# A change to a kernel

A Trainium2 kernel in Tile. Each change is traced through the code before it is run; then its result is given, and at the end why.

## The inputs

From the reference program:

~~~python
kernel_name = 'mk_metaformer_d2_conv_nhwc96_c025c0'
~~~

The reference program's inputs, by name, type and shape:

~~~text
x: float32 [8, 128, 128, 96]
L0_conv_w1: float32 [192, 96]
L0_conv_soa1_scale: float32 [1]
L0_conv_soa1_bias: float32 [1]
L0_conv_cw0: float32 [16, 9, 192, 2]
L0_conv_cw1: float32 [8, 4, 192, 2]
L0_conv_cw2: float32 [24, 13, 192, 2]
L0_conv_sp_w: float32 [48, 96]
L0_conv_bn_gamma: float32 [48]
L0_conv_bn_beta: float32 [48]
L0_conv_bn_mean: float32 [48]
L0_conv_bn_var: float32 [48]
L0_conv_fc1: float32 [36, 144]
L0_conv_mlp_scale: float32 [1]
L0_conv_mlp_bias: float32 [1]
L0_conv_fc2: float32 [576, 36]
L0_conv_w2: float32 [96, 192]
L0_ffn_W1: float32 [384, 96]
L0_ffn_b1: float32 [384]
L0_ffn_W2: float32 [96, 384]
L0_ffn_b2: float32 [96]
L1_conv_W_in: float32 [384, 96]
L1_conv_conv_w: float32 [192, 1, 3, 3]
L1_conv_conv_b: float32 [192]
L1_conv_x_proj_weight: float32 [2, 38, 192]
L1_conv_dt_projs_weight: float32 [2, 192, 6]
L1_conv_dt_projs_bias: float32 [2, 192]
L1_conv_A_logs: float32 [384, 16]
L1_conv_Ds: float32 [384]
L1_conv_W_out: float32 [96, 192]
L1_ffn_W1: float32 [384, 96]
L1_ffn_b1: float32 [384]
L1_ffn_W2: float32 [96, 384]
L1_ffn_b2: float32 [96]
~~~

## The kernel

This version passes the check below. Parts that the changes do not touch are left out, as marked.

~~~python
from contextlib import ExitStack
import concourse.bass as bass
import concourse.tile as tile
from concourse import mybir
from concourse.bass import ds
from concourse.masks import make_identity
from concourse._compat import with_exitstack
F32 = mybir.dt.float32
F16 = mybir.dt.float16
BF16 = mybir.dt.bfloat16
F8 = mybir.dt.float8e5
AF = mybir.ActivationFunctionType
ALU = mybir.AluOpType
PSUM = bass.MemoryType.PSUM
# ... lines 15 to 17 left out
M = 192
NS = 3
CWH = (16, 8, 24)
CWW = (9, 4, 13)
ROW = (0, 16, 24)
SC, RH = 48, 36
KW = 65
FF = 384
NST = 16
NR = 6
TC = 1024
NCH = L // TC
HB = TC // W
# ... lines 31 to 131 left out
def norm_steps(nc, pool, at, src, dst, dtype, eps, mhalf, total=None):
# ... lines 133 to 137 left out
    def centre(g, st):
        st["ln_d"] = pool.tile(wide, F32, tag="ln_d", name="ln_d", bufs=4)
        nc.vector.scalar_tensor_tensor(
            st["ln_d"], st["ln_s"].to_broadcast(wide), -1.0 / C, st[src], ALU.mult, ALU.add
# ... lines 142 to 152 left out
    def result(g, st):
        st[dst] = pool.tile(wide, dtype, tag=dst, name=dst)
        nc.vector.tensor_tensor(
            st[dst], st["ln_d"], st["ln_r"].to_broadcast(wide), ALU.mult, saturate=False
        )
    return list(zip(at, (total or sums, centre, square, var, scale, result)))
class Ffn:
    def __init__(self, nc, cpool, lpool, name, w1t, b1, w2t, b2, ident8, mhalf):
# ... lines 161 to 163 left out
        self.w1 = cpool.tile([C, FF], F8, name=f"{name}_w1")
        nc.vector.tensor_copy(self.w1, w1f, saturate=False)
# ... lines 166 to 176 left out
        nc.sync.dma_start(b2f, row(b2, 128))
        b28 = lpool.tile([128, C], F8, name=f"{name}_b28")
        nc.vector.tensor_copy(b28, b2f, saturate=False)
        self.b2 = cpool.tile([128, 1, C], F32, name=f"{name}_b2")
        nc.vector.tensor_copy(self.b2[:, 0, :], b28)
    def steps(self, pool, ring, at, src, dst, total=None):
# ... lines 183 to 187 left out
            for j in range(TG):
                nc.tensor.matmul(
                    pt[:, j * 128 : (j + 1) * 128],
                    st["ff_xq"][:, j, :],
                    self.ident8,
                    start=True,
                    stop=True,
                )
        def turned(g, st):
            st["ff_xt"] = pool.tile([C, nt], F8, tag="ff_xt", name="ff_xt")
            nc.scalar.activation(st["ff_xt"], st["ff_pt"], AF.Copy, saturate=False)
            st["ff_hq"] = pool.tile([128, nk, nt], F8, tag="ff_hq", name="ff_hq")
        def hidden(k):
            def f(g, st):
                st["ff_ph", k] = ring([128, nt])
                nc.tensor.matmul(
                    st["ff_ph", k],
                    self.w1[:, k * 128 : (k + 1) * 128],
                    st["ff_xt"],
                    start=True,
                    stop=True,
                )
            return f
        def half(k):
            def f(g, st):
                st["ff_h1", k] = pool.tile([128, nt], F16, tag="ff_h1", name="ff_h1", bufs=4)
                nc.scalar.copy(st["ff_h1", k], st["ff_ph", k])
            return f
        def relu(k):
            def f(g, st):
                st["ff_h2", k] = pool.tile([128, nt], F16, tag="ff_h2", name="ff_h2", bufs=4)
                if k == 0:
                    nc.scalar.activation(
                        st["ff_h2", k], st["ff_h1", k], AF.Relu, bias=self.b1[:, k : k + 1]
                    )
                else:
                    nc.vector.tensor_scalar(
                        st["ff_h2", k], st["ff_h1", k], self.b1[:, k : k + 1], 0.0, ALU.add, ALU.max
                    )
            return f
        def round8(k):
            def f(g, st):
                nc.vector.tensor_copy(st["ff_hq"][:, k, :], st["ff_h2", k], saturate=False)
            return f
        def second(g, st):
            py = st["ff_py"] = ring([128, TG, C])
            for j in range(TG):
                for k in range(nk):
                    nc.tensor.matmul(
                        py[:, j, :],
                        st["ff_hq"][:, k, j * 128 : (j + 1) * 128],
                        self.w2[:, k, :],
                        start=(k == 0),
                        stop=(k == nk - 1),
                    )
        def half2(g, st):
            st["ff_y1"] = pool.tile([128, TG, C], F16, tag="ff_y1", name="ff_y1")
            nc.scalar.copy(st["ff_y1"], st["ff_py"])
        def bias2(g, st):
            st["ff_y2"] = pool.tile([128, TG, C], F16, tag="ff_y2", name="ff_y2")
            nc.gpsimd.tensor_tensor(
                st["ff_y2"], st["ff_y1"], self.b2.to_broadcast([128, TG, C]), ALU.add
            )
        def add(g, st):
            st["ff_x"] = pool.tile([128, TG, C + 1], F32, tag=dst, name=dst, bufs=3)
            st[dst] = st["ff_x"][:, :, 0:C]
            nc.gpsimd.tensor_tensor(st[dst], st[src], st["ff_y2"], ALU.add)
        return norm_steps(nc, pool, at["norm"], src, "ff_xq", F8, 1e-5, self.mhalf, total) + [
            (at["turn"], turn),
            (at["turned"], turned),
            *((at["hidden"][k], hidden(k)) for k in range(nk)),
            *((at["half"][k], half(k)) for k in range(nk)),
            *((at["relu"][k], relu(k)) for k in range(nk)),
            *((at["round8"][k], round8(k)) for k in range(nk)),
            (at["second"], second),
            (at["half2"], half2),
            (at["bias2"], bias2),
            (at["add"], add),
        ]
class Upsample:
    def __init__(self, ctx, tc, p):
        self.nc = nc = tc.nc
        one = ctx.enter_context(tc.tile_pool(name="up1", bufs=1))
        self.two = ctx.enter_context(tc.tile_pool(name="up2", bufs=3))
        self.psum = ctx.enter_context(tc.tile_pool(name="upp", bufs=4, space=PSUM))
        cw = one.tile([96, 32, M * 2], F32, name="cw")
        nc.vector.memset(cw[:, 0:16], 0.0)
        nc.gpsimd.memset(cw[:, 16:32], 0.0)
        self.rw = one.tile([96, KW], F32, name="rw")
        nc.sync.dma_start(self.rw, p.rwt)
        for s, src in enumerate((p.cw0, p.cw1, p.cw2)):
            nc.sync.dma_start(cw[32 * s : 32 * s + CWW[s], 0 : CWH[s], :], src)
        self.cw = cw.rearrange("p h (m c) -> p h m c", c=2)
        self.z = one.tile([128, (HB + 1) * W], F32, name="z")
        nc.gpsimd.memset(self.z, 0.0)
    def zero_rows(self, xcd):
        for b in range(B):
            for c in (slice(0, 128), slice(128, M)):
                n = c.stop - c.start
                self.nc.sync.dma_start(xcd[b, c, 0, :], self.z[:n, 0:W])
                yield
                self.nc.sync.dma_start(
                    xcd[b, c, H + 1 : XROWS, :], self.z[:n, :].rearrange("p (h w) -> p h w", w=W)
                )
                yield
    def run(self, tall, xcd):
        nc, G = self.nc, 3
        fills = self.zero_rows(xcd)
        rest = tall[48:64].rearrange("h m k -> (h m k)").rearrange("(p x) -> p x", p=128)
        n = rest.shape[1] // 3
        for i in range(3):
            nc.sync.dma_start(rest[:, i * n : (i + 1) * n], self.z[:, 0:n])
        for g in range(M // G):
            ps = self.psum.tile([96, G, 2, KW], F32, tag="up", name="up")
            for i in range(G):
                for c in range(2):
                    for s in range(NS):
                        q = slice(32 * s, 32 * s + CWW[s])
                        nc.tensor.matmul(
                            ps[32 * s : 32 * s + 32, i, c, :],
                            self.cw[q, :, g * G + i, c],
                            self.rw[q, :],
                            start=True,
                            stop=True,
                        )
            t = self.two.tile([96, G, 2 * KW], F32, tag="upt", name="upt")
            nc.scalar.copy(t, ps.rearrange("p g c k -> p g (c k)"))
            for s in range(NS):
                nc.sync.dma_start(
                    tall[ROW[s] : ROW[s] + CWH[s], g * G : (g + 1) * G, :],
                    t[32 * s : 32 * s + CWH[s]],
                )
            if g % 2 == 1:
                next(fills, None)
        for _ in fills:
            pass
def layer0(tc, p, tall, x2d, xcd, zsd):
    nc = tc.nc
    with ExitStack() as ctx:
        cp = ctx.enter_context(tc.tile_pool(name="l0c", bufs=1))
        gp = ctx.enter_context(tc.tile_pool(name="l0g", bufs=1))
        up = ExitStack()
        upsample = Upsample(up, tc, p)
        def ring(shape):
            return psum.tile(shape, F32, tag="ring", name="ring")
        ident = cp.tile([128, 128], F32, name="ident")
        make_identity(nc, ident)
        ident8 = cp.tile([128, 128], F8, name="ident8")
        nc.vector.tensor_copy(ident8, ident, saturate=False)
        mhalf = cp.tile([128, TG, 1], F32, name="mhalf")
        nc.vector.memset(mhalf, -0.5)
        def load(name, src, shape):
            t = cp.tile(shape, F32, name=name)
            nc.sync.dma_start(t, src)
            return t
        cos = load("cos", p.cos, [128, 128])
        sin = load("sin", p.sin, [128, 128])
        fw = load("fw", p.fw, [128, 2 * KW])
        fh = load("fh", p.fh, [128, 2, 128])
        iw = load("iw", p.iw, [128, 128])
        rht = load("rht", p.rht, [128, 128])
        smask = load("smask", p.smask, [128, NS])
        w1 = load("w1", p.w1t, [C, M])
        w2 = cp.tile([C, 2, C + 1], F32, name="w2")
        nc.sync.dma_start(w2[:, :, 0:C], p.w2t.rearrange("(k p) c -> p k c", p=C))
        nc.vector.reduce_sum(w2[:, :, C : C + 1], w2[:, :, 0:C], axis=mybir.AxisListType.X)
        spw = cp.tile([C, 64], F32, name="spw")
        nc.vector.memset(spw, 0.0)
        nc.sync.dma_start(spw[:, 0:SC], p.spt)
        fc1a = load("fc1a", p.fc1t[0:C, :], [C, RH])
        fc1b = cp.tile([128, RH], F32, name="fc1b")
        nc.vector.memset(fc1b, 0.0)
        for r in range(2):
            nc.sync.dma_start(fc1b[64 * r : 64 * r + SC, :], p.fc1t[C : C + SC, :])
        fc2 = load("fc2", p.fc2t, [RH, NS * M])
        win = load("win", p.wint, [C, 4 * C])
        s1 = load("s1", row(p.soa1_scale, 128), [128, 1])
        s1b = load("s1b", row(p.soa1_bias, 128), [128, 1])
        ms = load("ms", row(p.mlp_scale, RH), [RH, 1])
        mb = load("mb", row(p.mlp_bias, RH), [RH, 1])
        def load2(name, src):
            t = cp.tile([128, 1], F32, name=name)
            nc.vector.memset(t, 0.0)
            for r in range(2):
                nc.sync.dma_start(t[64 * r : 64 * r + SC], col(src))
            return t
        gam = load2("gam", p.bn_gamma)
        bet = load2("bet", p.bn_beta)
        bmean = load2("bmean", p.bn_mean)
        bvar = load2("bvar", p.bn_var)
        bns = cp.tile([128, 1], F32, name="bns")
        nc.vector.tensor_scalar(bns, bvar, 1e-5, None, ALU.add)
        nc.gpsimd.tensor_tensor(bns, bns, mhalf[:, 0, :], ALU.pow)
        nc.vector.tensor_tensor(bns, bns, gam, ALU.mult)
        bnb = cp.tile([128, 1], F32, name="bnb")
        nc.vector.tensor_tensor(bnb, bmean, bns, ALU.mult)
        nc.vector.tensor_tensor(bnb, bet, bnb, ALU.subtract)
        with tc.tile_pool(name="l0f", bufs=1) as lp:
            ffn = Ffn(nc, cp, lp, "f0", p.f0_w1t, p.f0_b1, p.f0_w2t, p.f0_b2, ident8, mhalf)
        upsample.run(tall, xcd)
        up.close()
        wk = ctx.enter_context(tc.tile_pool(name="l0w", bufs=2))
        psum = ctx.enter_context(tc.tile_pool(name="l0p", bufs=8, space=PSUM))
        img = cp.tile([128, H, M], F32, name="img")
        gacc = cp.tile([C, NTG], F32, name="gacc")
        sacc = cp.tile([128, NTG], F32, name="sacc")
        rsel = cp.tile([128, M // 6, 3, 1], F32, name="rsel")
        xsum = cp.tile([128, NTG, TG, 1], F32, name="xsum")
        def tokens(x, b, g):
            return x[ds(b, 1), g * TG : (g + 1) * TG, :, :].rearrange("o h w c -> w (o h) c")
        def first_steps(b, wk, at):
            def load(g, st):
                st["x"] = wk.tile([128, TG, C], F32, tag="ax", name="ax", bufs=3)
                nc.sync.dma_start(st["x"], tokens(p.x, b, g))
            def turn(g, st):
# ... lines 403 to 428 left out
            def project(jj):
                def f(g, st):
                    px = st["px", jj] = ring([128, 2, M])
                    for j in range(2):
                        h = 2 * jj + j
                        nc.tensor.matmul(
                            px[:, j, :],
                            st["xnt"][:, h * 128 : (h + 1) * 128],
                            w1,
# ... lines 438 to 451 left out
            def keep(jj):
                def f(g, st):
                    h = g * TG + 2 * jj
                    nc.vector.tensor_scalar(
# ... lines 456 to 459 left out
                        ALU.mult,
# ... lines 461 to 478 left out
        def gate_steps():
# ... lines 480 to 483 left out
            def means():
                nc.vector.reduce_sum(small("gs", [C, 1]), gacc, axis=mybir.AxisListType.X)
                nc.vector.tensor_scalar(small("gm", [C, 1]), st["gs"], 1.0 / L, None, ALU.mult)
                nc.vector.reduce_sum(small("ss", [128, 1]), sacc, axis=mybir.AxisListType.X)
                nc.vector.tensor_scalar(small("sm", [128, 1]), st["ss"], 1.0 / L, None, ALU.mult)
# ... lines 489 to 492 left out
            def hidden():
                nc.vector.tensor_scalar(small("hr", [RH, 1]), st["ph"], 0.0, None, ALU.max)
                nc.vector.scalar_tensor_tensor(
                    small("h2", [RH, 1]), st["hr"], ms, st["hr"], ALU.mult, ALU.mult
# ... lines 497 to 506 left out
            def logits(i):
                def f():
                    if i == 0:
                        small("lg", [128, NS, M])
                    nc.scalar.copy(st["lg"][:, i, :], st["pl", i])
                return f
            def largest():
# ... lines 514 to 516 left out
                for i in range(NS):
# ... lines 518 to 520 left out
            def weights():
# ... lines 522 to 526 left out
                nc.vector.tensor_scalar(mix, lg[:, 0, :], smask[:, 0:1], None, ALU.mult)
                for i in range(1, NS):
                    nc.vector.scalar_tensor_tensor(
                        mix, lg[:, i, :], smask[:, i : i + 1], mix, ALU.mult, ALU.add
                    )
                for r in range(2):
                    q = slice(64 * r, 64 * r + 64)
# ... lines 534 to 536 left out
                    nc.vector.tensor_tensor(rsel[q, :, :, 0], a, b, ALU.mult)
            return [
# ... lines 539 to 541 left out
                *((4.2 + 0.1 * i, expand(i)) for i in range(NS)),
                *((4.9 + 0.5 * i, logits(i)) for i in range(NS)),
# ... lines 544 to 547 left out
        def filter_steps(wk, at):
            G = 3
            pair = {}
            def load(g, st):
                if g % 2 == 0:
                    pair["tm", g] = wk.tile([128, G, 2 * KW], F32, tag="x0", name="tm", bufs=3)
                    for r in range(2):
                        nc.sync.dma_start(
                            pair["tm", g][64 * r : 64 * r + 64],
                            tall[:, (g + r) * G : (g + r + 1) * G, :],
                        )
            def mix(g, st):
                if g % 2 == 0:
                    pair["tr", g] = wk.tile([128, G, 2 * KW], F32, tag="axn", name="tr")
                    nc.gpsimd.tensor_tensor(
                        pair["tr", g],
                        pair["tm", g],
                        rsel[:, g // 2].to_broadcast([128, G, 2 * KW]),
                        ALU.mult,
                    )
            def resize(g, st):
                if g % 2 == 0:
                    for r in range(2):
                        q = slice(64 * r, 64 * r + 48)
                        pair["pc", g + r] = ring([128, G, 2 * KW])
# ... lines 573 to 575 left out
            def resized(g, st):
                st["cb"] = wk.tile([128, G, 2, KW], F32, tag="x1", name="cb", bufs=3)
                nc.scalar.copy(st["cb"].rearrange("p g c k -> p g (c k)"), pair["pc", g])
            def fold(g, st):
                st["fo"] = wk.tile([128, G, H], F32, tag="ln_d", name="fo", bufs=4)
                x = img[:, :, g * G : (g + 1) * G].rearrange("p h i -> p i h")
                nc.vector.tensor_copy(st["fo"][:, :, 0], x[:, :, 0])
                nc.vector.tensor_tensor(
                    st["fo"][:, :, 1:KW], x[:, :, 1:KW], x[:, :, H - 1 : KW - 2 : -1], ALU.add
                )
                nc.vector.tensor_tensor(
                    st["fo"][:, :, KW:H],
                    x[:, :, 1 : KW - 1],
                    x[:, :, H - 1 : KW - 1 : -1],
                    ALU.subtract,
                )
            def along_w(g, st):
                st["pw"] = ring([128, G, 2, KW])
                for i in range(G):
# ... lines 595 to 601 left out
            def swapped(g, st):
                st["sp"] = wk.tile([128, 2, G, KW], F32, tag="xs", name="sp")
                nc.scalar.copy(
# ... lines 605 to 607 left out
            def straight(g, st):
                nc.scalar.copy(
                    st["sp"][0:KW].rearrange("p c g k -> p g c k"), st["pw"][0:KW]
                )
            def along_h(g, st):
                st["pf"] = ring([128, 2, G, KW])
# ... lines 614 to 622 left out
            def by_real(g, st):
                st["yr"] = wk.tile([128, G, 2, KW], F32, tag="axnt", name="yr", bufs=3)
                nc.vector.tensor_tensor(
                    st["yr"],
                    st["pf"],
                    st["cb"][:, :, 0:1, :].to_broadcast([128, G, 2, KW]),
                    ALU.mult,
                )
            def by_imag(g, st):
                st["yi"] = wk.tile([128, G, 2, KW], F32, tag="sj", name="yi")
                nc.vector.tensor_tensor(
                    st["yi"],
                    st["pf"],
                    st["cb"][:, :, 1:2, :].to_broadcast([128, G, 2, KW]),
                    ALU.mult,
                )
            def real(g, st):
                st["la"] = wk.tile([128, G, 128], F32, tag="r", name="la", bufs=3)
                nc.gpsimd.tensor_tensor(
                    st["la"][:, :, 0:KW], st["yr"][:, :, 0, :], st["yi"][:, :, 1, :], ALU.subtract
                )
            def imag(g, st):
                nc.gpsimd.tensor_tensor(
                    st["la"][:, :, KW:128],
                    st["yr"][:, :, 1, 1 : KW - 1],
                    st["yi"][:, :, 0, 1 : KW - 1],
                    ALU.add,
                )
            def imag2(g, st):
                st["lb"] = wk.tile([128, G, 128], F32, tag="q", name="lb", bufs=3)
                nc.vector.scalar_tensor_tensor(
                    st["lb"][:, :, 0:KW],
# ... lines 655 to 657 left out
                    ALU.mult,
                    ALU.subtract,
                )
            def real2(g, st):
                nc.scalar.copy(st["lb"][:, :, KW:128], st["la"][:, :, 1 : KW - 1])
            def back(g, st):
                st["pz"] = ring([128, G, H])
                for i in range(G):
# ... lines 666 to 671 left out
            def keep(g, st):
                nc.scalar.copy(
                    img[:, :, g * G : (g + 1) * G].rearrange("p h i -> p i h"), st["pz"]
# ... lines 675 to 684 left out
        def token_steps(b, wk, at):
# ... lines 686 to 688 left out
            def along_w(k):
                def f(g, st):
                    st["ps", k] = ring([C, TG * 128])
                    for j in range(TG):
                        nc.tensor.matmul(
                            st["ps", k][:, j * 128 : (j + 1) * 128],
# ... lines 695 to 700 left out
            def spatial(k):
                def f(g, st):
                    if "xs" not in st:
                        st["xs"] = wk.tile([C, 2, TG * 128], F32, tag="xs", name="xs")
                    if k == 0:
                        nc.scalar.copy(st["xs"][:, 0, :], st["ps", 0])
                    else:
                        nc.vector.tensor_copy(st["xs"][:, 1, :], st["ps", 1])
# ... lines 709 to 739 left out
            def turned(g, st):
                st["xnt"] = wk.tile([C, TG * 128], F32, tag="xnt", name="xnt")
                nc.scalar.copy(st["xnt"], st["pt"])
# ... lines 743 to 754 left out
            def inner0(g, st):
                nc.scalar.copy(st["xz"][:, 0], st["pi", 0])
# ... lines 757 to 893 left out
def tile_parts(bp, t):
    if t < 2:
        return [(slice(0, 128), 2 * bp + t, slice(0, 128))]
    return [(slice(64 * q, 64 * q + 64), 2 * bp + q, slice(128, M)) for q in range(2)]
def scan_layer(tc, p, x2d, xcd, zsd, ud, yfd, dld, dud, bcd, out):
    nc = tc.nc
    HALF = TC // 2
    NG = NST // 4
    NB = M // 32
    with ExitStack() as ctx:
        cp = ctx.enter_context(tc.tile_pool(name="scc", bufs=1))
# ... lines 905 to 910 left out
        kinds = (
            [(slice(0, 128), slice(0, 128))],
            [(slice(0, 64), slice(128, M)), (slice(64, 128), slice(128, M))],
# ... lines 914 to 916 left out
        for n in range(3):
            ch = slice(64 * n, 64 * n + 64)
            for r in range(2):
                q = slice(64 * r, 64 * r + 64)
# ... lines 921 to 923 left out
        for n in range(3):
            for j in range(6):
                tap = j if j < 3 else j + 3
                nc.vector.tensor_scalar(
                    cdiag[:, n, j, :], ident, cwt[:, n, tap : tap + 1], None, ALU.mult
                )
                r, o = (1, 0) if j < 3 else (0, 1)
                q = slice(64 * r, 64 * r + 64)
                nc.vector.tensor_scalar(
# ... lines 933 to 936 left out
                    ALU.mult,
                )
        with tc.tile_pool(name="scf", bufs=1) as lp:
            ffn = Ffn(nc, cp, lp, "f1", p.f1_w1t, p.f1_b1, p.f1_w2t, p.f1_b2, ident8, None)
        wk = ctx.enter_context(tc.tile_pool(name="scw", bufs=2))
        w1 = ctx.enter_context(tc.tile_pool(name="sc1", bufs=1))
        psa = ctx.enter_context(tc.tile_pool(name="scpa", bufs=2, space=PSUM))
        ps1 = ctx.enter_context(tc.tile_pool(name="scp1", bufs=1, space=PSUM))
# ... lines 945 to 975 left out
        def scan_constants():
            nc.sync.dma_start(at, p.a_logs)
            nc.scalar.activation(at, at, AF.Exp)
            nc.vector.tensor_scalar(at, at, -1.0, None, ALU.mult)
# ... lines 980 to 988 left out
            for n in range(3):
                nc.vector.tensor_scalar(ddiag[:, n, :], ident, dsum[:, n : n + 1], None, ALU.mult)
            nc.vector.memset(wo, 0.0)
            for h in range(2):
                q = slice(64 * h, 64 * h + 64)
# ... lines 994 to 998 left out
        def halves():
            return [(i, slice(i * HALF, (i + 1) * HALF)) for i in range(2)]
        def kind(t):
            return 0 if t < 2 else 1
        def conv_steps(plan, bp, c, slots):
# ... lines 1004 to 1034 left out
            def evict(t, st, i, hs):
                def f():
                    if i == 0:
                        st["pre"] = w1.tile([128, TC], F32, tag="pre", name="pre")
# ... lines 1039 to 1051 left out
            def store(t, st):
                def f():
                    for i in range(2):
                        rows = ud[bp % 2, t, 64 * i : 64 * i + 64, c * TC : (c + 1) * TC].rearrange(
                            "d (h r w) -> r d h w", r=2, w=W
                        )
                        for r in range(2):
                            nc.sync.dma_start(
                                rows[r],
                                st["pre"][64 * r : 64 * r + 64, i * HALF : (i + 1) * HALF].rearrange(
                                    "d (h w) -> d h w", w=W
                                ),
                            )
                return f
            for t, begin in enumerate(slots):
                st = {}
                plan(begin[4], load(t, st))
                for at, (i, hs) in zip(begin[:2], halves()):
                    for n, js in enumerate(((0, 1), (2, 3), (4, 5))):
                        plan(at + n * PL["tapd"], taps(t, st, i, js))
                    plan(at + PL["cev"], evict(t, st, i, hs))
                plan(begin[2], silu(t, st))
                plan(begin[3], store(t, st))
        def prepare_steps(plan, bp, d, c, k, at0):
            V = PL["dir"][d]
            k.u, k.du, k.px = [None] * 3, [None] * 3, {}
            def load(t):
                k.u[t] = w1.tile([128, TC], F32, tag=f"u{t}", name="u")
                nc.sync.dma_start(k.u[t], ud[bp % 2, t, :, c * TC : (c + 1) * TC])
            def project(i, hs):
                def f():
                    if i == 0:
                        k.bc = w1.tile([NX, TC], F32, tag="bc", name="bc")
                    px = ps1.tile([NX, HALF], F32, tag="pp", name="px")
                    for t in range(3):
                        nc.tensor.matmul(
                            px, xpw[:, d, t, :], k.u[t][:, hs], start=(t == 0), stop=(t == 2)
                        )
                    k.px[hs.start] = px
                return f
            def projected(hs):
                nc.scalar.copy(k.bc[:, hs], k.px[hs.start])
            def store_bc():
                nc.sync.dma_start(bcd[k.s], k.bc[0 : 4 * NST])
            def delta(t, st, i, hs):
                def f():
                    pd = ps1.tile([128, HALF], F32, tag="pp", name="pd")
                    nc.tensor.matmul(
                        pd, dtw[4 * NST : NX, d, t, :], k.bc[4 * NST : NX, hs], start=True, stop=True
                    )
                    st["pd", i] = pd
                return f
            def biased(t, st, i, hs):
                if i == 0:
                    st["w"] = w1.tile([128, TC], F32, tag="w", name="w")
                bias = dtb[:, d, kind(t) : kind(t) + 1]
                nc.scalar.activation(st["w"][:, hs], st["pd", i], AF.Identity, bias=bias)
            def softplus(st):
                nc.scalar.activation(st["w"], st["w"], AF.Softplus)
                nc.scalar.preload_act_table_set("natural_log_exp_and_others")
            def store(t, st):
                nc.sync.dma_start(dld[k.s, t], st["w"])
            def mul(t, st):
                k.du[t] = w1.tile([128, TC], F32, tag=f"du{t}", name="du")
                nc.gpsimd.tensor_tensor(k.du[t], st["w"], k.u[t], ALU.mult)
            def store_du(t):
                nc.sync.dma_start(dud[k.s, t], k.du[t])
            for t, at in enumerate(V["pu"]):
                plan(at0 + at, lambda t=t: load(t))
            for i, hs in halves():
                plan(at0 + V["px"][i], project(i, hs))
                plan(at0 + V["pxe"][i], lambda hs=hs: projected(hs))
            plan(at0 + V["sbc"], store_bc)
            for t, at in zip((0, 2, 1), V["prep"]):
                st = {}
                for i, hs in halves():
                    plan(at0 + at[i], delta(t, st, i, hs))
                    plan(
                        at0 + at[i] + V["pde"],
                        lambda t=t, st=st, i=i, hs=hs: biased(t, st, i, hs),
                    )
                plan(at0 + at[2], lambda st=st: softplus(st))
                plan(at0 + at[4], lambda t=t, st=st: mul(t, st))
                plan(at0 + at[3], lambda t=t, st=st: store(t, st))
                plan(at0 + at[5], lambda t=t: store_du(t))
        def scan_steps(plan, bp, d, c, k, at0, share):
            V = PL["dir"][d]
            bt, ct = {}, {}
            def states(what, b2, j):
                lo = what * NST + b2 * NST + 4 * j
                return (
                    bcd[k.s, lo : lo + 4, :]
                    .rearrange("(o i) t -> o i t", o=1)
                    .to_broadcast([32, 4, TC])
                )
            def load_b(b2, j):
                def f():
                    x = bt[b2, j] = wk.tile([128, 2, TC], F32, tag="bt", name="bt", bufs=3)
                    for i in range(2):
                        nc.sync.dma_start(x[:, i, :], states(0, b2, j + i))
                return f
            def load_c(b2, j):
                def f():
                    x = ct[b2, j] = wk.tile([128, TC], F32, tag="ct", name="ct", bufs=5)
                    nc.sync.dma_start(x, states(2, b2, j))
                return f
            def load_delta(blk):
                t, r = blk["t"], blk["r"]
                def f():
                    blk["dl"] = wk.tile([128, TC], F32, tag="dlb", name="dlb", bufs=3)
                    nc.sync.dma_start(
                        blk["dl"],
                        dld[k.s, t, 32 * r : 32 * r + 32, :]
                        .rearrange("(d o) t -> d o t", o=1)
                        .to_broadcast([32, 4, TC]),
                    )
                return f
            def spread(blk):
                def f():
                    blk["du"] = ps1.tile([128, TC], F32, tag="dub", name="dub")
                    for i, hs in halves():
                        nc.tensor.matmul(
                            blk["du"][:, hs],
                            selx[:, blk["r"], :],
                            k.du[blk["t"]][:, hs],
                            start=True,
                            stop=True,
                        )
                return f
            def decay(blk, j, un):
                def f():
                    un["da"] = psa.tile([128, TC], F32, tag="da", name="da")
                    nc.scalar.activation(
                        un["da"], blk["dl"], AF.Exp, scale=at[:, d, blk["kb"], j : j + 1]
                    )
                return f
            def states_of(blk, j, units):
                hp = wk.tile([128, 2, TC], F32, tag="hp", name="hp", bufs=4)
                for i in range(2):
                    units[j + i]["h"] = hp[:, i, :]
                return hp
            def inject(blk, j, units):
                def f():
                    shared = blk["share"] if j == 2 else 0
                    if shared == 2:
                        return
                    hp = blk["hp"] if shared else states_of(blk, j, units)
                    n = 1 if shared else 2
                    nc.vector.tensor_tensor(
                        hp[:, 0:n, :],
                        bt[blk["b2"], j][:, 0:n, :],
                        blk["du"].rearrange("p (o t) -> p o t", o=1).to_broadcast([128, n, TC]),
                        ALU.mult,
                    )
                return f
            def fetch(blk):
                def f():
                    blk["dus"] = w1.tile([128, TC], F32, tag="dus", name="dus")
                    lo = 32 * blk["r"]
                    nc.sync.dma_start(
                        blk["dus"],
                        dud[k.s, blk["t"], lo : lo + 32, :]
                        .rearrange("(d o) t -> d o t", o=1)
                        .to_broadcast([32, 4, TC]),
                    )
                return f
            def inject_shared(blk, units):
                def f():
                    hp = blk["hp"] = states_of(blk, 2, units)
                    if blk["share"] == 2:
                        nc.gpsimd.tensor_tensor(
                            hp,
                            bt[blk["b2"], 2],
                            blk["dus"].rearrange("p (o t) -> p o t", o=1).to_broadcast([128, 2, TC]),
                            ALU.mult,
                        )
                    else:
                        nc.gpsimd.tensor_tensor(
                            hp[:, 1, :], bt[blk["b2"], 2][:, 1, :], blk["dus"], ALU.mult
                        )
                return f
            def scan(blk, j, units):
                un = units[j]
                n = (4 * blk["t"] + blk["r"]) * NG + j
                un["init"] = h0[:, d, n : n + 1]
                def f():
                    h, da = un["h"], un["da"]
                    if d == 1:
                        h, da = h[:, ::-1], da[:, ::-1]
                    nc.vector.tensor_tensor_scan(
                        h, da, h, un["init"], op0=ALU.mult, op1=ALU.add
                    )
                return f
            def keep(un):
                def f():
                    last = TC - 1 if d == 0 else 0
                    nc.scalar.copy(un["init"], un["h"][:, last : last + 1])
                return f
            def read(blk, j, un):
                def f():
                    un["hc"] = wk.tile([128, TC], F32, tag="hc", name="hc", bufs=3)
                    nc.gpsimd.tensor_tensor(un["hc"], un["h"], ct[blk["b2"], j], ALU.mult)
                return f
            def total(blk, j, un, pr):
                def f():
                    y = pr["y"]
                    for i, hs in halves():
                        q = slice(64 * i + 32 * blk["k2"], 64 * i + 32 * blk["k2"] + 32)
                        nc.tensor.matmul(
                            y[q, :],
                            sely,
                            un["hc"][:, hs],
                            start=False,
                            stop=(j == NG - 1),
                        )
                return f
            def outer(x, ch):
                return x[ch : ch + 64, c * TC : (c + 1) * TC].rearrange("d (h t) -> h d t", h=2)
            def of_batch(x, pr):
                return x[ds(bp * 2 + pr["b2"], 1), :, :].rearrange("o d t -> (o d) t")
            def load_pair(pr):
                def f():
                    yf = pr["yf"] = wk.tile([128, HALF], F32, tag="yf", name="yf")
                    if d == 0:
                        src = outer(ud[bp % 2, pr["t"]], pr["lo"])
                        for i in range(2):
                            nc.sync.dma_start(yf[64 * i : 64 * i + 64, :], src[i])
                    else:
                        nc.sync.dma_start(yf, yfd[pr["m"], :, c * HALF : (c + 1) * HALF])
                return f
            def load_z(pr):
                def f():
                    if d == 1:
                        pr["zs"] = wk.tile([128, HALF], F32, tag="zs", name="zs")
                        src = outer(of_batch(zsd, pr), pr["ch"])
                        for i in range(2):
                            nc.sync.dma_start(pr["zs"][64 * i : 64 * i + 64, :], src[i])
                return f
            def open_pair(pr):
                def f():
                    pr["y"] = ps1.tile([128, HALF], F32, tag="y", name="y")
                    w = ddiag[:, pr["ch"] // 64, :] if d == 0 else ident
                    nc.tensor.matmul(pr["y"], w, pr["yf"], start=True, stop=False)
                return f
            def close_pair(pr):
                def f():
                    pr["yo"] = wk.tile([128, HALF], F32, tag="yo", name="yo", bufs=4)
                    nc.scalar.copy(pr["yo"], pr["y"])
                return f
            def gate(pr):
                def f():
                    if d == 1:
                        nc.gpsimd.tensor_tensor(pr["yo"], pr["yo"], pr["zs"], ALU.mult)
                return f
            def store_pair(pr):
                def f():
                    if d == 0:
                        nc.sync.dma_start(yfd[pr["m"], :, c * HALF : (c + 1) * HALF], pr["yo"])
                return f
            prs = []
            pairs = [(0, 0, 0), (0, 0, 1), (0, 2, 0), (1, 2, 1), (1, 1, 0), (1, 1, 1)]
            for m, (b2, t, rr) in enumerate(pairs):
                gm = at0 + 8 * m
                pr = {"b2": b2, "ch": 64 * rr if t < 2 else 128, "m": m, "t": t, "lo": 64 * rr}
                prs.append(pr)
                if m % 3 == 0:
                    plan(gm + V["lb"][0], load_b(b2, 0))
                    plan(gm + V["lb"][1], load_b(b2, 2))
                    for j, at1 in enumerate(V["lc"]):
                        plan(gm + at1, load_c(b2, j))
                plan(gm + V["lp"], load_pair(pr))
                plan(gm + V["lz"], load_z(pr))
                plan(gm + V["open"], open_pair(pr))
                for k2 in range(2):
                    gb = gm + 4 * k2
                    r = 2 * rr + k2
                    blk = {"t": t, "r": r, "k2": k2, "b2": b2, "kb": r if t < 2 else 4 + k2}
                    blk["share"] = share[2 * m + k2]
                    plan(gb + V["ld"], load_delta(blk))
                    plan(gb + V["spread"], spread(blk))
                    units = [{} for _ in range(NG)]
                    if blk["share"]:
                        plan(gb + V["fetch"], fetch(blk))
                        plan(gb + V["ishare"], inject_shared(blk, units))
                    for j, un in enumerate(units):
                        g = gb + j
                        plan(g + V["decay"][j], decay(blk, j, un))
                        plan(g + V["keep"][j], keep(un))
                        plan(g + V["read"][j], read(blk, j, un))
                        plan(g + V["total"][j], total(blk, j, un, pr))
# ... lines 1342 to 1354 left out
        def finish_steps(plan, bp, c, prs, i, at0, x2_at, at):
            st = {}
            b2 = prs[0]["b2"]
            nt = TG * W
            nk = FF // 128
            def tokens(x):
                rows = x[ds(bp * 2 + b2, 1), c * HB : (c + 1) * HB, :, :]
# ... lines 1362 to 1365 left out
            def project():
                po = st["po"] = ps1.tile([128, 2, 2, C + 1], F32, tag="pp", name="po")
                nc.tensor.matmul(po, ident, st["x2"], start=True, stop=False)
                for r in range(2):
                    t = slice(i * 256 + r, (i + 1) * 256, 2)
# ... lines 1371 to 1380 left out
            def residual():
                st["x3"] = wk.tile([128, TG, C + 1], F32, tag="x3", name="x3", bufs=3)
                nc.scalar.copy(st["x3"], st["po"].rearrange("p h r c -> p (h r) c"))
            def mean():
                st["s"] = small("ln_s")
                nc.gpsimd.tensor_scalar(
                    st["s"], st["x3"][:, :, C : C + 1], -1.0 / C, None, ALU.mult
                )
            def var(js):
                def f():
                    if js[0] == 0:
                        st["v"] = small("ln_v")
                    for j in js:
                        sq = w1.tile([128, C], F32, tag="ln_q", name="ln_q")
# ... lines 1395 to 1402 left out
            def scale():
                nc.scalar.activation(st["v"], st["v"], AF.Ln, bias=eps, scale=1.0 / C)
                nc.scalar.activation(st["v"], st["v"], AF.Exp, scale=-0.5)
                nc.gpsimd.tensor_tensor(st["s"], st["s"], st["v"], ALU.mult)
# ... lines 1407 to 1434 left out
            def hidden(k):
                def f():
                    ph = st["ph", k] = ps1.tile([128, nt], F32, tag="pp", name="ph")
                    nc.tensor.matmul(
                        ph,
                        ffn.w1[:, k * 128 : (k + 1) * 128],
# ... lines 1441 to 1445 left out
            def half(k):
                def f():
                    st["h1", k] = wk.tile([128, nt], F16, tag="ff_h1", name="ff_h1")
                    nc.scalar.copy(st["h1", k], st["ph", k])
# ... lines 1450 to 1462 left out
                st["py"] = ps1.tile([128, TG, C], F32, tag="pp", name="py")
# ... lines 1464 to 1472 left out
            def half2():
                st["y1"] = wk.tile([128, TG, C], F16, tag="ff_h1", name="ff_y1")
                nc.scalar.copy(st["y1"], st["py"])
            def bias2():
                nc.gpsimd.tensor_tensor(
                    st["y1"], st["y1"], ffn.b2.to_broadcast([128, TG, C]), ALU.add
# ... lines 1479 to 1514 left out
        with tc.manual_schedule():
# ... lines 1516 to 1519 left out
            for bp in range(B // 2):
# ... lines 1521 to 1524 left out
                for n, (d, c) in enumerate(jobs):
# ... lines 1526 to 1530 left out
                    if d == 1:
                        for b2 in range(2):
                            for i in range(2):
                                finish_steps(
                                    plan, bp, c, prs[3 * b2 : 3 * b2 + 3], i, at0, *FINISH[b2][i]
# ... lines 1536 to 1541 left out
def kernel_body(ctx: ExitStack, tc: tile.TileContext, p: Params, out: bass.AP):
    nc = tc.nc
    dp = ctx.enter_context(tc.tile_pool(name="scratch", bufs=1, space=DRAM))
    tall = dp.tile([64, M, 2 * KW], F32, name="tall")
# ... lines 1546 to 1550 left out
    dld = dp.tile([4, 3, 128, TC], F32, name="dld")
    dud = dp.tile([4, 3, 128, TC], F32, name="dud")
    bcd = dp.tile([4, 4 * NST, TC], F32, name="bcd")
    layer0(tc, p, tall, x2d, xcd, zsd)
# ... lines 1555 to 1562 left out
def _constants():
# ... lines 1564 to 1575 left out
    fw = np.concatenate([cos[:, :KW], -sin[:, :KW]], 1) / 128
    fh = np.stack([np.concatenate([cos[:KW], s * sin[1 : KW - 1]], 0) for s in (1, -1)], 1)
    fh[KW - 1] /= 2
    k = np.full((KW, 1), 2.0)
    k[0] = k[KW - 1] = 1.0
    iw = np.concatenate([k * cos[:KW], -2 * sin[1 : KW - 1]], 0) / 128
    rht = np.zeros((128, H))
    smask = np.zeros((128, NS))
    rwt = np.zeros((96, KW))
    for s in range(NS):
        for r in range(2):
            lo = 64 * r + ROW[s]
            rht[lo : lo + CWH[s]] = resize(CWH[s], H).T
            smask[lo : lo + CWH[s], s] = 1
        rwt[32 * s : 32 * s + CWW[s]] = resize(CWW[s], KW).T
# ... lines 1591 to 1599 left out
def kernel(**inputs):
# ... lines 1601 to 1640 left out
    for s in range(NS):
        cw = a[f"L0_conv_cw{s}"]
        given[f"cw{s}"] = cw.transpose(1, 0, 2, 3).reshape(CWW[s], CWH[s], 2 * M)
# ... lines 1644 to 1656 left out
~~~

## The check

Each version is built for the chip and then run in the instruction-level simulator with its race detector on. The run must end, and the outputs must be finite and agree with the reference within bounds. A version can fail by a data race, a semaphore race, a deadlock, NaN or inf, wrong values, a read of memory that it has not written, or a refusal by the build. The simulator fills memory that was never written with NaN and refuses most reads of bytes that still belong to an earlier tile. Tile gives a tile its slot at its first write; tiles of one tag take their slots in the order in which the code first writes them, while other ready work may be reordered; a deadlock over slots is found when the kernel is built.

## Change 1, to the kernel above

~~~diff
--- before.py
+++ after.py
@@ -1137,6 +1137,8 @@
         def scan_steps(plan, bp, d, c, k, at0, share):
             V = PL["dir"][d]
             bt, ct = {}, {}
+            def gsw(blk, j):
+                return j == 3 and 4 * blk["t"] + blk["r"] == 11
             def states(what, b2, j):
                 lo = what * NST + b2 * NST + 4 * j
                 return (
@@ -1180,7 +1182,10 @@
                 return f
             def decay(blk, j, un):
                 def f():
-                    un["da"] = psa.tile([128, TC], F32, tag="da", name="da")
+                    if gsw(blk, j):
+                        un["da"] = w1.tile([128, TC], F32, tag="das", name="das")
+                    else:
+                        un["da"] = psa.tile([128, TC], F32, tag="da", name="da")
                     nc.scalar.activation(
                         un["da"], blk["dl"], AF.Exp, scale=at[:, d, blk["kb"], j : j + 1]
                     )
@@ -1238,7 +1243,8 @@
                     h, da = un["h"], un["da"]
                     if d == 1:
                         h, da = h[:, ::-1], da[:, ::-1]
-                    nc.vector.tensor_tensor_scan(
+                    eng = nc.gpsimd if gsw(blk, j) else nc.vector
+                    eng.tensor_tensor_scan(
                         h, da, h, un["init"], op0=ALU.mult, op1=ALU.add
                     )
                 return f
@@ -1249,8 +1255,9 @@
                 return f
             def read(blk, j, un):
                 def f():
-                    un["hc"] = wk.tile([128, TC], F32, tag="hc", name="hc", bufs=3)
-                    nc.gpsimd.tensor_tensor(un["hc"], un["h"], ct[blk["b2"], j], ALU.mult)
+                    un["hc"] = wk.tile([128, TC], F32, tag="hc", name="hc", bufs=2)
+                    eng = nc.vector if gsw(blk, j) else nc.gpsimd
+                    eng.tensor_tensor(un["hc"], un["h"], ct[blk["b2"], j], ALU.mult)
                 return f
             def total(blk, j, un, pr):
                 def f():
~~~

### Trace

1. The diff, hunk by hunk.
 - Hunk 1 adds `gsw(blk, j)`, true for `j == 3 and 4 * t + r == 11`.
 - Hunk 2 changes `decay`. For that unit `un["da"]` comes from `w1` (SBUF, tag `das`, bufs=1, [128, 1024] F32), not from `psa` (PSUM, tag `da`, bufs=2).
 - Hunk 3 changes `scan`. For that unit `tensor_tensor_scan` is issued from gpsimd.
 - Hunk 4 changes `read`. Tag `hc` goes from 3 slots to 2, and the multiply of that unit goes to the vector engine.

2. Which units does the predicate pick? `pairs` is (0,0,0), (0,0,1), (0,2,0), (1,2,1), (1,1,0), (1,1,1), and `r = 2 * rr + k2`. With t=0, r is 0..3, giving 0..3. With t=1 it gives 4..7. With t=2 and rr=0 it gives 8 and 9; with t=2 and rr=1 (m=3) it gives 10 and 11. So only m=3, k2=1 has 11. With `NG = NST // 4` = 4, j=3 is its last unit. That is one unit out of 48 in each (d, c) job. `decay`, `scan` and `read` all receive the same `blk` and `j`, so the three choices agree. `plan` passes `decay(blk, j, un)` and `read(blk, j, un)`. The call of `scan` is in left-out lines, but its signature did not change.

3. Are the names bound? `gsw` is defined in `scan_steps` before the closures use it. In `scan`, `j` is the argument. `w1` in `scan_layer` is the pool "sc1"; the `w1` tile of `layer0` is in another function. In `f` of `scan`, `eng` is local. In `read`, `eng` is local as well. No name is unbound.

4. Would the Pool scan touch PSUM? The Trainium skill, on PSUM, says GpSimd can neither read nor write it. The operands are `h, da, h, un["init"]`. `h` is `hp[:, i, :]` from `wk`, SBUF. `da` for this unit is now from `w1`, SBUF. `un["init"] = h0[:, d, n : n + 1]` is written by `nc.scalar.copy`; the allocation of `h0` is left out. The only PSUM pools printed in this function are `psa` and `ps1`, and a carried state kept across chunks in one of those would be odd, but the line is unseen. The line `un["da"] = w1.tile(...)` is what keeps the large operand legal.

5. Is the scan itself legal on gpsimd? The Trainium skill does not say whether Pool has this instruction; it names the scan only in the VectorE start-partition check. The operands are fp32, all 128 partitions, at most two tensor inputs, ops mult and add. The reversed view `[:, ::-1]` is an element step of -1 in the free dimension. Nothing printed refuses it, and nothing printed proves it. This stays an open risk for the build.

6. The scan is in place, with `h` as input and output. Element k of the output needs element k of `h` and the previous output. A sequential recurrence reads k before writing k. Core k of Pool serves its own 16 partitions in each instruction, and the recurrence runs along the free dimension, so no cross-core data is needed. If this block is shared, the gpsimd write of `hp` by `inject_shared` is in the same partitions too, and Tile tracks the dependence as well.

7. Space. `das` adds 1024 × 4 = 4096 bytes per partition. `hc` loses one slot of [128, 1024] F32, also 4096 bytes. Net growth is 0 bytes; both sizes are already multiples of any printed padding. The total is therefore the passing total. PSUM use of `psa` is unchanged.

8. Slot order of `das`. One write per job, by the activation in `decay`. The only reader is the scan of that unit. The next writer is the next job's decay, 48 units later. The previous scan must be planned before that; even with jobs overlapped, the same unit of the next job lies a full job away. One slot suffices. `da` in PSUM now skips one allocation, which only loosens its two slots.

9. `hc` with 2 slots. The writer is `read`, the last reader is the matmul in `total`. Slot reuse now makes read(n+2) wait until total(n) has finished; earlier it was read(n+3). The deciding numbers are `V["read"][j]` and `V["total"][j]`, in `PL`, which is left out. Units start one plan unit apart (`g = gb + j`). If the reads too are one unit apart, a total lag under two units puts total(0) before read(2). A lag between two and three units would then give read(2) before total(0) under `manual_schedule`, and the build could report a deadlock if total(0) depended on work held up behind read(2). `total` is a short pair of matmuls whose only unit-specific input is `hc`, so a lag near one unit is the natural plan, but the printed lines do not close this. The last unit of a pair must also finish before `close_pair`, on which `yo` waits; that favours a short lag.

10. Cross-engine order of the chosen unit. The scan on gpsimd waits for the activation's `das` and for `hp`. The vector multiply in `read` reads `un["h"]` and `ct`, after the gpsimd scan. `keep` on scalar reads the last column of `h` after the scan. These are accesses of Tile tiles, and Tile places the semaphores. The scan precedes `read` in the plan as for every unit, so moving engines keeps a topological order and adds no queue cycle. WAR on `hc` between the vector write and a former PE read follows the slot release.

11. Engine pair hazards. The vector multiply has two SBUF inputs, `h` and `ct`; both start at partition 0, so the different-quadrant hang does not apply. Pool and VectorE share a port pair as an exclusive lock; that costs time, not values. `un["hc"]` is fully written, [128, TC], before `total` reads its halves.

12. Values. The scan of unit 11/3 uses the same `init`, the same `da` values in fp32, and the same direction. The multiply has the same operands. Nothing changes the result beyond rounding. `das` is fully written over 1024 columns, so no NaN arises.

13. Weighing. Two risks remain: the Pool scan being refused, and an `hc` deadlock if the total lag is too long. Neither is shown by a printed line. The riskiest new access is the Pool read of the decay factors, closed by `un["da"] = w1.tile([128, TC], F32, tag="das", name="das")`. The space swap is exact and the engine swap is consistent in all three closures. The forecast is that the version passes, with deadlock over `hc` and a build refusal as the alternatives.

Verdict before the run: it passes the check (chance of passing: 60 in 100).

### Result

The version was refused by the build.

~~~text
ValueError: I-65242: Engine Pool is invalid for TensorScalarPtr instruction. Must be DVE. A tensor_tensor_scan runs only on the Vector engine (DVE), and the compiler refuses the program. Use nc.vector.tensor_tensor_scan
  line 1562, in kernel_body: scan_layer(tc, p, x2d, xcd, zsd, ud, yfd, dld, dud, bcd, out)
  line 1547, in scan_layer: plan.emit(digits=4)
  line 129, in emit: f()
  line 1247, in f: eng.tensor_tensor_scan(
~~~

## Why change 1 failed

Another version passed the same check. Against the failing version (the hunks that bear on the fault; 2 others are left out):

~~~diff
--- before.py
+++ after.py
@@ -1137,8 +1140,6 @@
         def scan_steps(plan, bp, d, c, k, at0, share):
             V = PL["dir"][d]
             bt, ct = {}, {}
-            def gsw(blk, j):
-                return j == 3 and 4 * blk["t"] + blk["r"] == 11
             def states(what, b2, j):
                 lo = what * NST + b2 * NST + 4 * j
                 return (
@@ -1182,10 +1183,7 @@
                 return f
             def decay(blk, j, un):
                 def f():
-                    if gsw(blk, j):
-                        un["da"] = w1.tile([128, TC], F32, tag="das", name="das")
-                    else:
-                        un["da"] = psa.tile([128, TC], F32, tag="da", name="da")
+                    un["da"] = psa.tile([128, TC], F32, tag="da", name="da")
                     nc.scalar.activation(
                         un["da"], blk["dl"], AF.Exp, scale=at[:, d, blk["kb"], j : j + 1]
                     )
@@ -1243,8 +1241,7 @@
                     h, da = un["h"], un["da"]
                     if d == 1:
                         h, da = h[:, ::-1], da[:, ::-1]
-                    eng = nc.gpsimd if gsw(blk, j) else nc.vector
-                    eng.tensor_tensor_scan(
+                    nc.vector.tensor_tensor_scan(
                         h, da, h, un["init"], op0=ALU.mult, op1=ALU.add
                     )
                 return f
@@ -1255,9 +1252,8 @@
                 return f
             def read(blk, j, un):
                 def f():
-                    un["hc"] = wk.tile([128, TC], F32, tag="hc", name="hc", bufs=2)
-                    eng = nc.vector if gsw(blk, j) else nc.gpsimd
-                    eng.tensor_tensor(un["hc"], un["h"], ct[blk["b2"], j], ALU.mult)
+                    un["hc"] = wk.tile([128, TC], F32, tag="hc", name="hc", bufs=3)
+                    nc.gpsimd.tensor_tensor(un["hc"], un["h"], ct[blk["b2"], j], ALU.mult)
                 return f
             def total(blk, j, un, pr):
                 def f():
~~~

The deciding rule comes from the message: "A tensor_tensor_scan runs only on the Vector engine (DVE)". `gsw` is true for `j == 3` and `4 * blk["t"] + blk["r"] == 11`, so t=2, r=3. That is the second block of pair `(1, 2, 1)`, one unit of the 48 in each job. For it, `eng = nc.gpsimd if gsw(blk, j) else nc.vector` selects Pool, and `eng.tensor_tensor_scan(` asks Pool for the scan. The build runs the planned closures in `plan.emit`. When it reaches this one it raises "Engine Pool is invalid for TensorScalarPtr instruction. Must be DVE."

Operand placement plays no part in the message. Moving `da` to SBUF under tag `das` removes a PSUM operand, but the instruction remains on an engine that may not have it.

The repair's `nc.vector.tensor_tensor_scan(` removes the illegal request, which is a cure. Deleting `gsw` and restoring `psa` for `da` and `nc.gpsimd` with `bufs=3` for `hc` only withdraw the rest of the experiment.

On a chip. The build refuses this version, so no program exists and nothing reaches a chip.

The trace in hindsight. Step 5 asked the right question and left it open: "Nothing printed refuses it, and nothing printed proves it." Step 13 then forecast a pass, treating an unproved engine as probably legal. It also called the Pool read of the decay factors the riskiest new access and closed it by the move to SBUF, but the greater risk was the scan instruction itself on Pool, which that move does not touch. In the passing kernel the scan is issued only by `nc.vector.tensor_tensor_scan(`, while the printed gpsimd compute calls are `memset`, `tensor_tensor` and `tensor_scalar`. The Trainium skill's VectorE page lists `tensor_tensor_scan` among operations whose operands are checked there, and its GPSIMD page names no scan. That does not prove refusal, but it should have outweighed the tidy space swap.

Step 10's claim that moving engines "adds no queue cycle" can stand: the plan order is unchanged, and in it every producer precedes its consumer. The slot wait is a separate matter: step 9 leaned on a "natural plan" for two `hc` slots, with the offsets not printed. Whether they would deadlock was not tested, since the refusal ended the build. The passing version has `bufs=3`, so it lacks that risk. The count of 48 and the zero net growth in step 7 recount correctly.

To carry over. When a change moves an instruction to another engine, check first that this engine has the instruction at all. For `tensor_tensor_scan`, only the Vector engine is accepted, however legal its operands' memory is.
